# A change to a kernel

A Trainium2 kernel in raw Bass. Each change is traced through the code before it is run; then its result is given, and at the end why.

## The inputs

From the reference program:

~~~python
kernel_name = 'mk_lm_tower_d1_tok_ids1024_r4_5637e9'
~~~

The reference program's inputs, by name, type and shape:

~~~text
x: int32 [2, 1024]
L0_tok_domain_map: int32 [50257]
L0_tok_emb_table: float32 [50257, 256]
L0_tok_W_exp: float32 [8, 32, 256]
L0_tok_W_proj: float32 [8, 256, 32]
L0_attn_qkv_w: float32 [768, 256]
L0_attn_out_proj_w: float32 [256, 256]
L0_attn_out_gate_w: float32 [256, 256]
L0_attn_out_gate_b: float32 [256]
L0_attn_decay_param: float32 [8]
L0_attn_conv_w: float32 [256, 1, 4]
L0_attn_conv_b: float32 [256]
L0_attn_pw_w: float32 [256, 256]
L0_attn_gate_w: float32 [256, 512]
L0_attn_w1: float32 [704, 256]
L0_attn_w2: float32 [704, 256]
L0_attn_w3: float32 [256, 704]
L0_attn_norm1_w: float32 [256]
L0_attn_norm2_w: float32 [256]
L0_ffn_w1: float32 [256, 1024]
L0_ffn_b1: float32 [1024]
L0_ffn_w2: float32 [1024, 256]
L0_ffn_b2: float32 [256]
~~~

## The kernel

This version passes the check below. Parts that the changes do not touch are left out, as marked.

~~~python
import concourse.bass as bass
from concourse import mybir
from contextlib import ExitStack
B, T, D = 2, 1024, 256
N_DOM, EXP = 8, 32
NH = 8
KS = 4
INTER = 704
FF = 1024
P = 128
CH = 512
NC = B * T // CH
TT = CH // P
KD = D // P
HALO = KS - 1
UP = (INTER + P - 1) // P
INTER_TAIL = INTER - (UP - 1) * P
KF = FF // P
ROUND_256 = 1.5 * 2.0 ** 15
ROUND_4 = 1.5 * 2.0 ** 21
SEG = 0.25
V_NORM1, V_NORM2 = 0, KD
V_CONVW = 2 * KD
V_CONVB = V_CONVW + KD * KS
V_GATEB = V_CONVB + KD
V_DECAY = V_GATEB + KD
V_DOM = V_DECAY + KD
V_B1 = V_DOM + KD
V_EPS_LN = V_B1 + KF
V_EPS_RMS = V_EPS_LN + 1
V_LEFT = V_EPS_RMS + 1
V_RIGHT = V_LEFT + 1
V_MHALF = V_RIGHT + 1
NV = V_MHALF + 1
def lm_tower_kernel(nc, ids, emb, dommap, vec, ident, ones_in, headcols, b2bc, w_exp, w_proj, w_qkv, w_pw,
# ... lines 36 to 40 left out
    ALU = mybir.AluOpType
    ACT = mybir.ActivationFunctionType
    ctx = ExitStack()
    with ctx:
        def sb(name, shape, dt=fp32):
            return ctx.enter_context(nc.sbuf_tensor(name, shape, dt))
        def sem(name):
            return ctx.enter_context(nc.semaphore(name))
# ... lines 49 to 51 left out
        ones = sb("ones", [P, P])
# ... lines 53 to 61 left out
        wf2 = sb("wf2", [P, KF, D])
# ... lines 63 to 66 left out
        wf1_hi, wf1_lo = sb("wf1_hi", [P, KD, FF], fp32r), sb("wf1_lo", [P, KD, FF], fp32r)
# ... lines 68 to 74 left out
        h0_kept = sb("h0_kept", [P, TT * D])
# ... lines 76 to 82 left out
        x_hi, x_lo = sb("x_hi", [P, KD, CH], fp32r), sb("x_lo", [P, KD, CH], fp32r)
# ... lines 84 to 110 left out
        zsq = sact
        msz = sb("msz", [P, 2, TT])
        diag = sb("diag", [P, TT, P])
        h1 = sb("h1", [P, TT * D])
# ... lines 115 to 117 left out
        nn = sb("nn", [P, TT * D])
        h2 = nn[:, :].rearrange("p (m n) -> p m n", m=KD)
        ring = sb("ring", [P, 10, CH])
        xq, seg, gl, gr, dx = (ring[:, 2 * i:2 * i + 2, :] for i in range(5))
# ... lines 122 to 128 left out
        pa = [ctx.enter_context(nc.psum_tensor(f"pa{i}", [P, CH], fp32)) for i in range(4)]
        pf = [ctx.enter_context(nc.psum_tensor(f"pf{i}", [P, CH], fp32)) for i in range(4)]
# ... lines 131 to 155 left out
        msz_ok = sem("msz_ok")
# ... lines 157 to 189 left out
        h1_ok = sem("h1_ok")
# ... lines 191 to 200 left out
        attn_ok = sem("attn_ok")
# ... lines 202 to 209 left out
        act3_ok = sem("act3_ok")
        sact_ok = sem("sact_ok")
        nT_ps = sem("nT_ps")
        nT_hi_ok = sem("nT_hi_ok")
# ... lines 214 to 224 left out
        yT_ps = sem("yT_ps")
# ... lines 226 to 238 left out
        mixed_ok = sem("mixed_ok")
# ... lines 240 to 244 left out
        nT_lo_ok = sem("nT_lo_ok")
        hid_ps = sem("hid_ps")
        xq_ok = sem("xq_ok")
        hq_ok = sem("hq_ok")
        out_ps = sem("out_ps")
# ... lines 250 to 254 left out
        def col(j, n=1):
            return vecs[:, j:j + n]
        def col4(j):
            return vecs[:, j:j + 1].broadcast_to([P, TT])
        def flat(w):
            return w[:, :, :].rearrange("p k n -> p (k n)")
        def as32(x):
            return x.bitcast(fp32)
        def wait_prev(eng, s, n, c):
            if not isinstance(c, int):
                eng.wait_ge(s, c * n)
            elif c > 0:
                eng.wait_ge(s, c * n)
        def up_bank(j):
            return 2 * ((j + 1) % 2)
# ... lines 270 to 307 left out
            def inverse_root(dst, src, done):
                nc.gpsimd.tensor_tensor(dst, src, col4(V_MHALF), ALU.pow).then_inc(done, 1)
# ... lines 310 to 322 left out
            def key_value(c):
                for m in range(KD):
                    pool.wait_ge(kk_ok, 2 * c + m + 1)
                    pool.wait_ge(vv_ok, 2 * c + m + 1)
                    nc.gpsimd.tensor_tensor(kv[:, m, :], kk[:, m, :], vv[:, m, :], ALU.mult).then_inc(kv_ok, 1)
            def z_norm(c):
                pool.wait_ge(msz_ok, c + 1)
                wait_prev(pool, diag_ok, TT, c)
                inverse_root(msz[:, 1, :], msz[:, 0, :], rz_ok)
            def ln2(c):
                pool.wait_ge(mv2_ok, 3 * c + 3)
                wait_prev(pool, nn_ok, TT, c)
                inverse_root(rs2[:, :], mv2[:, :, 2], rstd2_ok)
            def slope(c, g):
                pool.wait_ge(gelu_ok, 2 * KF * c + 2 * g + 2)
                nc.gpsimd.tensor_tensor(gr[:, g % 2, :], gr[:, g % 2, :], gl[:, g % 2, :], ALU.subtract).then_inc(dg_ok, 1)
                pool.wait_ge(dg_ok, KF * c + g + 1)
                pool.wait_ge(dx_ok, KF * c + g + 1)
                nc.gpsimd.tensor_tensor(dx[:, g % 2, :], dx[:, g % 2, :], gr[:, g % 2, :], ALU.mult).then_inc(dxg_ok, 1)
# ... lines 342 to 371 left out
        def _(act):
            def copy_psum(dst, src, done, scale=1.0):
                nc.scalar.activation(dst, src, ACT.Copy, scale=scale).then_inc(done, 1)
            def token_in(c):
                wait_prev(act, glma_ok, 2, c)
                for m in range(KD):
                    act.wait_ge(baseT_ps, 2 * c + m + 1)
                    copy_psum(baseT[:, m, :], pa[m][:, :], baseT_ok)
                act.wait_ge(dom_ps, c + 1)
                copy_psum(dom_rows[:, :], pa[2][:, :], dom_rows_ok)
            def rms_scale(c):
                act.wait_ge(rms1_ok, c + 1)
                for t in range(TT):
                    act.wait_ge(y_ok, TT * c + t + 1)
                    nc.scalar.activation(hn[:, t * D:(t + 1) * D], y[:, t * D:(t + 1) * D], ACT.Copy, scale=rs1[:, 3, t:t + 1]
                                         ).then_inc(hn_ok, 1)
            def norm_in(c):
                act.wait_ge(halo_in, c + 1)
                wait_prev(act, lma_ok, 2, c)
                for m in range(KD):
                    act.wait_ge(hnT_ps, 2 * c + m + 1)
                    nc.scalar.activation(x_hi[:, m, :], pa[m][:, :], ACT.Copy, scale=col(V_NORM1 + m)).then_inc(hn_hi_ok, 1)
                    nc.scalar.activation(hnT[:, m, HALO:], pa[m][:, :], ACT.Copy, scale=col(V_NORM1 + m)).then_inc(hnT_ok, 1)
            def keys_in(c):
                wait_prev(act, gomv_ok, 2, c)
                for m in range(KD):
                    act.wait_ge(k_ps, 2 * c + m + 1)
                    nc.scalar.activation(kneg[:, m, :], pa[2 + m][:, :], ACT.Relu, scale=-1.0).then_inc(kneg_ok, 1)
                for m in range(KD):
                    act.wait_ge(kneg_ok, 2 * c + m + 1)
                    nc.scalar.activation(kneg[:, m, :], kneg[:, m, :], ACT.Exp, scale=-1.0).then_inc(kexp_ok, 1)
            def values_queries_in(c):
                for m in range(KD):
                    act.wait_ge(v_ps, 2 * c + m + 1)
                    copy_psum(vv[:, m, :], pa[m][:, :], vv_ok)
                for m in range(KD):
                    act.wait_ge(q_ps, 2 * c + m + 1)
                    nc.scalar.activation(qneg[:, m, :], pa[2 + m][:, :], ACT.Relu, scale=-1.0).then_inc(qneg_ok, 1)
                for m in range(KD):
                    act.wait_ge(qneg_ok, 2 * c + m + 1)
                    nc.scalar.activation(qneg[:, m, :], qneg[:, m, :], ACT.Exp, scale=-1.0).then_inc(qexp_ok, 1)
            def conv_tanh(c):
                for m in range(KD):
                    act.wait_ge(conv_step, 2 * KS * c + KD * (KS - 1) + m + 1)
                    nc.scalar.activation(conv[:, m, :], conv2[:, m, :], ACT.Tanh, scale=0.5).then_inc(tconv_ok, 1)
            def keep_h0(c):
                wait_prev(act, h1_ok, 2, c)
                act.wait_ge(h0_ok, 2 * c + 2)
                nc.scalar.activation(h0_kept[:, :], h0[:, :], ACT.Copy).then_inc(kept_ok, 1)
            def local_out(c):
                for m in range(KD):
                    act.wait_ge(local_ps, 2 * c + m + 1)
                    copy_psum(local[:, m, :], pa[m][:, :], local_ok, scale=0.5)
            def widen(c):
                act.wait_ge(rden_ok, c + 1)
                act.wait_ge(state_out, 2 * c + 1)
                nc.scalar.activation(rden_wide[:, :, :].rearrange("p m n -> p (m n)").rearrange("p (h e) -> p h e", e=D // NH),
                                     dens[:, 1, :].unsqueeze(2).broadcast_to([P, TT * NH, D // NH]), ACT.Copy
                                     ).then_inc(wide_ok, 1)
            def gate_tanh(c):
                for m in range(KD):
                    act.wait_ge(gate_ps, 2 * c + m + 1)
                    nc.scalar.activation(gate[:, m, :], pa[m][:, :], ACT.Tanh, scale=0.5, bias=half_gateb[:, m:m + 1]
                                         ).then_inc(gate_ok, 1)
            def attn_out(c):
                for m in range(KD):
                    act.wait_ge(attn_ps, 2 * c + m + 1)
                    copy_psum(attn[:, m, :], pa[2 + m][:, :], attn_ok)
            def mix_tanh(c):
                for m in range(KD):
                    act.wait_ge(mix_ps, 2 * c + m + 1)
                    nc.scalar.activation(gmix[:, m, :], pa[m][:, :], ACT.Tanh, scale=0.5).then_inc(gmix_ok, 1)
            def z_square(c):
                for m in range(KD):
                    act.wait_ge(z_ok, 2 * c + m + 1)
                    nc.scalar.activation(zsq[:, m, :], z[:, m, :], ACT.Square).then_inc(zsq_ok, 1)
                act.wait_ge(ms_ps, c + 1)
                nc.scalar.activation(msz[:, 0, :], pf[3][:, 0:TT], ACT.Identity, scale=1.0 / D, bias=col(V_EPS_RMS)).then_inc(msz_ok, 1)
            def z_split(c):
                for m in range(KD):
                    act.wait_ge(h2_ok, 2 * c + m + 1)
                    nc.scalar.activation(x_hi[:, m, :], h2[:, m, :], ACT.Copy).then_inc(h2_hi_ok, 1)
            def up_silu(c, j):
                act.wait_ge(up_ps, UP * c + j + 1)
                if j >= 2:
                    act.wait_ge(act3_ok, UP * c + j - 1)
                w = P if j < UP - 1 else INTER_TAIL
                nc.scalar.activation(sact[0:w, j % 2, :], pf[up_bank(j)][0:w, :], ACT.Silu).then_inc(sact_ok, 1)
            def n_in(c):
                for m in range(KD):
                    act.wait_ge(nT_ps, 2 * c + m + 1)
                    copy_psum(x_hi[:, m, :], pf[2 + m][:, :], nT_hi_ok)
            def gelu_ends(c, g):
                act.wait_ge(seg_ok, KF * c + g + 1)
                if g >= 2:
                    act.wait_ge(yq_ok, KF * c + g - 1)
                else:
                    wait_prev(act, yq_ok, KF, c)
                nc.scalar.activation(gl[:, g % 2, :], seg[:, g % 2, :], ACT.Gelu, bias=col(V_LEFT)).then_inc(gelu_ok, 1)
                nc.scalar.activation(gr[:, g % 2, :], seg[:, g % 2, :], ACT.Gelu, bias=col(V_RIGHT)).then_inc(gelu_ok, 1)
            act.wait_ge(ld_vec, 16)
            nc.scalar.activation(decay[:, :], col(V_DECAY, KD), ACT.Sigmoid).then_inc(decay_sig, 1)
            nc.scalar.activation(half_gateb[:, :], col(V_GATEB, KD), ACT.Copy, scale=0.5).then_inc(half_ok, 1)
            act.wait_ge(ld_qkv, 16)
            nc.scalar.activation(flat(wqkv_hi), stage_qkv, ACT.Copy).then_inc(qkv_hi_ok, 1)
            token_in(0)
            act.wait_ge(ld_f1, 16)
            nc.scalar.activation(flat(wf1_hi), stage_f1, ACT.Copy).then_inc(f1_hi_ok, 1)
            rms_scale(0)
            keep_h0(0)
# ... lines 482 to 495 left out
            with act.Fori(1, NC) as c:
                f = c - 1
                token_in(c)
                for j in range(4):
                    up_silu(f, j)
                rms_scale(c)
                for j in range(4, UP):
                    up_silu(f, j)
                norm_in(c)
                conv_tanh(c)
                keys_in(c)
# ... lines 507 to 511 left out
                gelu_ends(f, 0)
                gelu_ends(f, 1)
                gelu_ends(f, 2)
                gelu_ends(f, 3)
                gate_tanh(c)
                gelu_ends(f, 4)
                gelu_ends(f, 5)
                attn_out(c)
                gelu_ends(f, 6)
                gelu_ends(f, 7)
                mix_tanh(c)
                z_square(c)
                z_split(c)
            last = NC - 1
            for j in range(UP):
                up_silu(last, j)
# ... lines 528 to 531 left out
        def _(dve):
            def doms(c):
                dve.wait_ge(got, 32 * TT * (c + 1))
                wait_prev(dve, dom_ps, 1, c)
                nc.vector.tensor_copy(dom_cols[:, :, :], dom_now[:, :].unsqueeze(2).broadcast_to([P, TT, P])
                                      ).then_inc(dom_cols_ok, 1)
            def mask(c):
                dve.wait_ge(dom_rows_ok, c + 1)
                for m in range(KD):
                    dve.wait_ge(exp_ps, 2 * c + m + 1)
                    nc.vector.scalar_tensor_tensor(masked[:, m, :], dom_rows[:, :], col(V_DOM + m), pa[m][:, :],
                                                   ALU.is_equal, ALU.mult).then_inc(masked_ok, 1)
            def moments(bn, mv, c, stats, part, done):
                dve.wait_ge(stats, (TT + 1) * (c + 1))
                nc.vector.tensor_tensor(mv[:, :, 3], bn[:, :, 1], bn[:, :, 4], ALU.subtract).then_inc(part, 1)
                nc.vector.tensor_tensor(mv[:, :, 0], bn[:, :, 1], bn[:, :, 4], ALU.add).then_inc(part, 1)
                nc.vector.tensor_tensor(mv[:, :, 1], bn[:, :, 2], bn[:, :, 5], ALU.add).then_inc(part, 1)
                dve.wait_ge(part, 4 * c + 1)
                nc.vector.scalar_tensor_tensor(mv[:, :, 3], mv[:, :, 3], 0.25, mv[:, :, 3], ALU.mult, ALU.mult).then_inc(part, 1)
# ... lines 551 to 571 left out
            def token_norm(c):
                wait_prev(dve, yT_ps, 2, c)
                wait_prev(dve, hn_ok, TT, c)
                dve.wait_ge(rstd1_ok, c + 1)
                for t in range(TT):
                    nc.vector.tensor_scalar(y[:, t * D:(t + 1) * D], h0[:, t * D:(t + 1) * D], mv1[:, t, 0:1], rs1[:, 0, t:t + 1],
                                            ALU.subtract, ALU.mult).then_inc(y_ok, 1)
            def norm_split(c):
                for m in range(KD):
                    dve.wait_ge(hn_hi_ok, 2 * c + m + 1)
                    dve.wait_ge(hnT_ok, 2 * c + m + 1)
                    nc.vector.tensor_tensor(x_lo[:, m, :], hnT[:, m, HALO:], as32(x_hi[:, m, :]), ALU.subtract).then_inc(hn_lo_ok, 1)
# ... lines 584 to 596 left out
            def conv_silu(c):
                for m in range(KD):
                    dve.wait_ge(tconv_ok, 2 * c + m + 1)
                    nc.vector.scalar_tensor_tensor(sconv[:, m, :], conv[:, m, :], 1.0, conv2[:, m, :], ALU.add, ALU.mult
                                                   ).then_inc(sconv_ok, 1)
            def keys(c):
                for m in range(KD):
                    dve.wait_ge(kexp_ok, 2 * c + m + 1)
                    nc.vector.scalar_tensor_tensor(kk[:, m, :], pa[2 + m][:, :], 1.0, kneg[:, m, :],
                                                   ALU.add, ALU.max).then_inc(kk_ok, 1)
                nc.vector.tensor_copy(state[:, :], states[:, bass.ds(c, 1), :].rearrange("p a s -> p (a s)")).then_inc(state_in, 1)
                dve.wait_ge(state_in, c + 1)
            def queries(c):
                for m in range(KD):
                    dve.wait_ge(qexp_ok, 2 * c + m + 1)
                    nc.vector.scalar_tensor_tensor(qq[:, m, :], pa[2 + m][:, :], 1.0, qneg[:, m, :],
                                                   ALU.add, ALU.max).then_inc(qq_ok, 1)
            def scans(c, run, src, m, s):
                nc.vector.tensor_tensor_scan(run[:, m, :], decay[:, m:m + 1].broadcast_to([P, CH]), src[:, m, :],
                                             state[:, s:s + 1], ALU.mult, ALU.add).then_inc(scan_ok, 1)
            def key_scans(c):
                for m in range(KD):
                    dve.wait_ge(kk_ok, 2 * c + m + 1)
                    scans(c, ks_run, kk, m, m)
            def query_keys(c):
                for m in range(KD):
                    dve.wait_ge(qq_ok, 2 * c + m + 1)
                    dve.wait_ge(scan_ok, 4 * c + m + 1)
                    nc.vector.tensor_tensor(qks[:, m, :], qq[:, m, :], ks_run[:, m, :], ALU.mult).then_inc(qks_ok, 1)
                nc.vector.tensor_copy(states[:, bass.ds(c + B, 1), 0:KD].rearrange("p a s -> p (a s)"), ks_run[:, :, CH - 1]
                                      ).then_inc(state_out, 1)
            def value_scans(c):
                for m in range(KD):
                    dve.wait_ge(kv_ok, 2 * c + m + 1)
                    scans(c, kv_run, kv, m, KD + m)
                for m in range(KD):
                    dve.wait_ge(scan_ok, 4 * c + KD + m + 1)
                    nc.vector.tensor_tensor(o[:, m, :], qq[:, m, :], kv_run[:, m, :], ALU.mult).then_inc(onum_ok, 1)
                nc.vector.tensor_copy(states[:, bass.ds(c + B, 1), KD:2 * KD].rearrange("p a s -> p (a s)"), kv_run[:, :, CH - 1]
                                      ).then_inc(state_out, 1)
            def denominators(c):
                dve.wait_ge(den_ps, c + 1)
                nc.vector.tensor_scalar(dens[:, 0, :], pa[2][:, 0:TT * NH], 1e-6, None, ALU.max).then_inc(den_ok, 1)
                dve.wait_ge(den_ok, c + 1)
                nc.vector.reciprocal(dens[:, 1, :], dens[:, 0, :]).then_inc(rden_ok, 1)
            def normalise(c):
                for m in range(KD):
                    dve.wait_ge(rdenT_ps, 2 * c + m + 1)
                    dve.wait_ge(onum_ok, 2 * c + m + 1)
                    nc.vector.tensor_tensor(o[:, m, :], o[:, m, :], pa[2 + m][:, :], ALU.mult).then_inc(o_ok, 1)
                for m in range(KD):
                    dve.wait_ge(o_ok, 2 * c + m + 1)
                    nc.vector.tensor_tensor(o2[:, m, :], o[:, m, :], vv[:, m, :], ALU.subtract).then_inc(omv_ok, 1)
            def gated(c):
                for m in range(KD):
                    dve.wait_ge(gate_ok, 2 * c + m + 1)
                    dve.wait_ge(omv_ok, 2 * c + m + 1)
                    nc.vector.scalar_tensor_tensor(gate[:, m, :], gate[:, m, :], 1.0, o2[:, m, :], ALU.add, ALU.mult
                                                   ).then_inc(gomv_ok, 1)
                for m in range(KD):
                    dve.wait_ge(gomv_ok, 2 * c + m + 1)
                    nc.vector.scalar_tensor_tensor(o2[:, m, :], gate[:, m, :], 0.5, vv[:, m, :], ALU.mult, ALU.add
                                                   ).then_inc(o2_ok, 1)
            def local_less_attn(c):
                for m in range(KD):
                    dve.wait_ge(attn_ok, 2 * c + m + 1)
                    nc.vector.tensor_tensor(mixed[:, m, :], local[:, m, :], attn[:, m, :], ALU.subtract).then_inc(lma_ok, 1)
            def mix(c):
                for m in range(KD):
                    dve.wait_ge(yT_ps, 2 * c + m + 1)
                    nc.vector.tensor_tensor(z[:, m, :], pa[2 + m][:, :], attn[:, m, :], ALU.add).then_inc(mixed_ok, 1)
                for m in range(KD):
                    dve.wait_ge(gmix_ok, 2 * c + m + 1)
                    dve.wait_ge(lma_ok, 2 * c + m + 1)
                    nc.vector.scalar_tensor_tensor(mixed[:, m, :], gmix[:, m, :], 1.0, mixed[:, m, :], ALU.add, ALU.mult
                                                   ).then_inc(glma_ok, 1)
                for m in range(KD):
                    dve.wait_ge(glma_ok, 2 * c + m + 1)
                    dve.wait_ge(mixed_ok, 2 * c + m + 1)
                    nc.vector.scalar_tensor_tensor(z[:, m, :], mixed[:, m, :], 0.5, z[:, m, :], ALU.mult, ALU.add
                                                   ).then_inc(z_ok, 1)
            def z_diagonal(c):
                dve.wait_ge(rz_ok, c + 1)
                for t in range(TT):
                    nc.vector.tensor_scalar(diag[:, t, :], idents[:, :], msz[:, 1, t:t + 1], None, ALU.mult).then_inc(diag_ok, 1)
            def z_norm(c):
                dve.wait_ge(rz_ps, c + 1)
                wait_prev(dve, nT_ps, 2, c)
                for m in range(KD):
                    nc.vector.scalar_tensor_tensor(h2[:, m, :], z[:, m, :], col(V_NORM2 + m), pf[2][:, :],
                                                   ALU.mult, ALU.mult).then_inc(h2_ok, 1)
            def z_split(c):
                for m in range(KD):
                    dve.wait_ge(h2_hi_ok, 2 * c + m + 1)
                    nc.vector.tensor_tensor(x_lo[:, m, :], h2[:, m, :], as32(x_hi[:, m, :]), ALU.subtract).then_inc(h2_lo_ok, 1)
            def up_gate(c, j):
                w = P if j < UP - 1 else INTER_TAIL
                dve.wait_ge(sact_ok, UP * c + j + 1)
                nc.vector.tensor_tensor(act3[0:w, j, :], pf[up_bank(j) + 1][0:w, :], sact[0:w, j % 2, :], ALU.mult
                                        ).then_inc(act3_ok, 1)
            def residual_norm(c):
                wait_prev(dve, stored, 16, c)
                for i in range(2):
                    cut = slice(2 * i * D, 2 * (i + 1) * D)
                    dve.wait_ge(ffn_ps, 2 * c + i + 1)
                    nc.vector.tensor_tensor(h1[:, cut], pf[i][:, :], h0_kept[:, cut], ALU.add).then_inc(h1_ok, 1)
                dve.wait_ge(h1_ok, 2 * c + 2)
                nc.vector.tensor_copy(seen[:, 1:2], h1[:, 0:1]).then_inc(bn2_ok, 1)
                for t in range(TT):
                    nc.vector.bn_stats(bn2[:, t, :], h1[:, t * D:(t + 1) * D]).then_inc(bn2_ok, 1)
                moments(bn2, mv2, c, bn2_ok, part2_ok, mv2_ok)
            def ln2(c):
                dve.wait_ge(rstd2_ok, c + 1)
                for t in range(TT):
                    nc.vector.tensor_scalar(nn[:, t * D:(t + 1) * D], h1[:, t * D:(t + 1) * D], mv2[:, t, 0:1],
                                            rs2[:, t:t + 1], ALU.subtract, ALU.mult).then_inc(nn_ok, 1)
            def n_split(c):
                for m in range(KD):
                    dve.wait_ge(nT_hi_ok, 2 * c + m + 1)
                    nc.vector.tensor_tensor(x_lo[:, m, :], pf[2 + m][:, :], as32(x_hi[:, m, :]), ALU.subtract).then_inc(nT_lo_ok, 1)
            def segment(c, g):
                dve.wait_ge(hid_ps, KF * c + g + 1)
                if g >= 2:
                    dve.wait_ge(dx_ok, KF * c + g - 1)
                else:
                    wait_prev(dve, fino_ok, 2, c)
                nc.vector.tensor_scalar(xq[:, g % 2, :], pf[g % 4][:, :], col(V_B1 + g), ROUND_256, ALU.add, ALU.add
                                        ).then_inc(xq_ok, 1)
                dve.wait_ge(xq_ok, KF * c + g + 1)
                if g >= 2:
                    dve.wait_ge(gelu_ok, 2 * KF * c + 2 * (g - 1))
                else:
                    wait_prev(dve, gelu_ok, 2 * KF, c)
                nc.vector.tensor_scalar(seg[:, g % 2, :], xq[:, g % 2, :], -(ROUND_256 + SEG / 2), ROUND_4, ALU.add, ALU.add
                                        ).then_inc(seg_ok, 1)
                dve.wait_ge(seg_ok, KF * c + g + 1)
                if g >= 2:
                    dve.wait_ge(hq_ok, KF * c + g - 1)
                else:
                    wait_prev(dve, hq_ok, KF, c)
                nc.vector.scalar_tensor_tensor(dx[:, g % 2, :], seg[:, g % 2, :], ROUND_256 - ROUND_4, xq[:, g % 2, :],
                                               ALU.add, ALU.subtract).then_inc(dx_ok, 1)
            def interpolate(c, g):
                dve.wait_ge(dxg_ok, KF * c + g + 1)
                nc.vector.scalar_tensor_tensor(dx[:, g % 2, :], dx[:, g % 2, :], -1.0 / SEG, gl[:, g % 2, :],
                                               ALU.mult, ALU.add).then_inc(yq_ok, 1)
                dve.wait_ge(yq_ok, KF * c + g + 1)
                nc.vector.tensor_scalar(hq[:, g, :], dx[:, g % 2, :], ROUND_256, ROUND_256, ALU.add, ALU.subtract
                                        ).then_inc(hq_ok, 1)
            def final(c, i):
                cut = slice(2 * i * D, 2 * (i + 1) * D)
                dve.wait_ge(out_ps, 2 * c + i + 1)
                dve.wait_ge(dx_ok, KF * c + KF)
                nc.vector.tensor_tensor(fin[:, cut], pf[i][:, :], b2_sb[:, :], ALU.add).then_inc(fin_ok, 1)
                dve.wait_ge(fin_ok, 2 * c + i + 1)
                nc.vector.tensor_scalar(fin[:, cut], fin[:, cut], ROUND_256, ROUND_256, ALU.add, ALU.subtract
                                        ).then_inc(finq_ok, 1)
                dve.wait_ge(finq_ok, 2 * c + i + 1)
                nc.vector.tensor_tensor(fin_o[:, cut], fin[:, cut], h1[:, cut], ALU.add).then_inc(fino_ok, 1)
            dve.wait_ge(ld_tok, 48)
            nc.vector.tensor_copy(ident16[:, :], idents[:, :]).then_inc(ident16_ok, 1)
# ... lines 758 to 775 left out
            dve.wait_ge(up_hi_ok, 1)
            nc.vector.tensor_tensor(flat(wup_lo), stage_up, as32(flat(wup_hi)), ALU.subtract).then_inc(up_lo_ok, 1)
            normalise(0)
            gated(0)
            local_less_attn(0)
            mix(0)
            z_diagonal(0)
            z_norm(0)
            z_split(0)
            dve.wait_ge(ld_f2, 32)
            with dve.Fori(1, NC) as c:
# ... lines 787 to 811 left out
                normalise(c)
                interpolate(f, 0)
                segment(f, 2)
                interpolate(f, 1)
                segment(f, 3)
                interpolate(f, 2)
                segment(f, 4)
                gated(c)
                interpolate(f, 3)
                segment(f, 5)
                interpolate(f, 4)
                segment(f, 6)
                local_less_attn(c)
                interpolate(f, 5)
                segment(f, 7)
                interpolate(f, 6)
                interpolate(f, 7)
                mix(c)
                z_diagonal(c)
                final(f, 0)
                z_norm(c)
                z_split(c)
                final(f, 1)
            last = NC - 1
            for j in range(UP):
                up_gate(last, j)
# ... lines 838 to 848 left out
        def _(pe):
            def product(ps, w, m, x, kt, done):
                for k in range(kt):
                    mm = nc.tensor.matmul(ps[:, :], w[:, k, m * P:(m + 1) * P], x[:, k, :], start=(k == 0), stop=(k == kt - 1))
                mm.then_inc(done, 1)
            def split_product(ps, w_hi, w_lo, col0, width=P):
                parts = ((w_lo, x_hi), (w_hi, x_lo), (w_hi, x_hi))
                for i, (w, x) in enumerate(parts):
                    for k in range(KD):
                        mm = nc.tensor.matmul(ps[0:width, :], w[:, k, col0:col0 + width], x[:, k, :],
                                              start=(i == 0 and k == 0), stop=(i == 2 and k == KD - 1))
                return mm
            def transposed(ps, x, m, done):
                for t in range(TT):
                    tr = nc.tensor.transpose(ps[:, t * P:(t + 1) * P], x[:, t * D + m * P:t * D + (m + 1) * P], idents[:, :])
                tr.then_inc(done, 1)
            def token_in(c):
                pe.wait_ge(got, 32 * TT * (c + 1))
                wait_prev(pe, gmix_ok, 2, c)
                for m in range(KD):
                    transposed(pa[m], base, m, baseT_ps)
                pe.wait_ge(dom_cols_ok, c + 1)
                wait_prev(pe, mixed_ok, 2, c)
                for t in range(TT):
                    mm = nc.tensor.matmul(pa[2][:, t * P:(t + 1) * P], dom_cols[:, t, :], ident16[:, :], start=True, stop=True)
                mm.then_inc(dom_ps, 1)
            def expand(c):
                pe.wait_ge(baseT_ok, 2 * c + 2)
                for m in range(KD):
                    product(pa[m], wexp, m, baseT, KD, exp_ps)
            def correct(c):
                pe.wait_ge(masked_ok, 2 * c + 2)
                for t in range(TT):
                    for k in range(KD):
                        mm = nc.tensor.matmul(pa[t // 2][:, (t % 2) * D:(t % 2 + 1) * D], masked[:, k, t * P:(t + 1) * P],
                                              wproj[:, k, :], start=(k == 0), stop=(k == KD - 1))
                    if t % 2:
                        mm.then_inc(corr_ps, 1)
            def norm_in(c):
                pe.wait_ge(hn_ok, TT * c + TT)
                for m in range(KD):
                    transposed(pa[m], hn, m, hnT_ps)
            def heads_in(c):
                pe.wait_ge(hn_lo_ok, 2 * c + 2)
                pe.wait_ge(hn_hi_ok, 2 * c + 2)
                pe.wait_ge(dom_rows_ok, c + 1)
                for m in range(KD):
                    split_product(pa[2 + m], wqkv_hi, wqkv_lo, (KD + m) * P).then_inc(k_ps, 1)
                for m in range(KD):
                    split_product(pa[m], wqkv_hi, wqkv_lo, (2 * KD + m) * P).then_inc(v_ps, 1)
                for m in range(KD):
                    pe.wait_ge(kk_ok, 2 * c + m + 1)
                    split_product(pa[2 + m], wqkv_hi, wqkv_lo, m * P).then_inc(q_ps, 1)
            def local_mix(c):
                pe.wait_ge(sconv_ok, 2 * c + 2)
                for m in range(KD):
                    pe.wait_ge(vv_ok, 2 * c + m + 1)
                    product(pa[m], wpw, m, sconv, KD, local_ps)
            def head_sums(c):
                pe.wait_ge(qks_ok, 2 * c + 2)
                for t in range(TT):
                    for m in range(KD):
                        mm = nc.tensor.matmul(pa[2][:, t * NH:(t + 1) * NH], qks[:, m, t * P:(t + 1) * P], head_cols[:, m, :],
                                              start=(m == 0), stop=(m == KD - 1))
                mm.then_inc(den_ps, 1)
            def head_scales(c):
                pe.wait_ge(wide_ok, c + 1)
                wide = rden_wide[:, :, :].rearrange("p m n -> p (m n)")
                for m in range(KD):
                    transposed(pa[2 + m], wide, m, rdenT_ps)
            def out_gate(c):
                pe.wait_ge(o_ok, 2 * c + 2)
                for m in range(KD):
                    pe.wait_ge(local_ok, 2 * c + m + 1)
                    product(pa[m], wgate, m, o, KD, gate_ps)
            def out_proj(c):
                pe.wait_ge(o2_ok, 2 * c + 2)
                for m in range(KD):
                    product(pa[2 + m], wout, m, o2, KD, attn_ps)
            def mix_gate(c):
                pe.wait_ge(attn_ok, 2 * c + 2)
                for m in range(KD):
                    for k in range(2 * KD):
                        x = local if k < KD else attn
                        mm = nc.tensor.matmul(pa[m][:, :], wmix[:, k, m * P:(m + 1) * P], x[:, k % KD, :],
                                              start=(k == 0), stop=(k == 2 * KD - 1))
                    mm.then_inc(mix_ps, 1)
                for m in range(KD):
                    transposed(pa[2 + m], y, m, yT_ps)
            def z_square_sum(c):
                pe.wait_ge(zsq_ok, 2 * c + 2)
                wait_prev(pe, xq_ok, KF, c)
                for t in range(TT):
                    for k in range(KD):
                        mm = nc.tensor.matmul(pf[3][:, t:t + 1], zsq[:, k, t * P:(t + 1) * P], ones[:, 0:1],
                                              start=(k == 0), stop=(k == KD - 1))
                mm.then_inc(ms_ps, 1)
            def z_scale(c):
                pe.wait_ge(diag_ok, TT * c + TT)
                nc.tensor.matmul(pf[2][:, :], ones[:, :], diag[:, :, :].rearrange("p t n -> p (t n)"), start=True, stop=True
                                 ).then_inc(rz_ps, 1)
            def up(c, j):
                if j == 0:
                    pe.wait_ge(h2_lo_ok, 2 * c + 2)
                    pe.wait_ge(h2_hi_ok, 2 * c + 2)
                if j == 1:
                    wait_prev(pe, fin_ok, 2, c)
                if j >= 2:
                    pe.wait_ge(act3_ok, UP * c + j - 1)
                i = up_bank(j)
                split_product(pf[i], wup_hi, wup_lo, j * P)
                split_product(pf[i + 1], wup_hi, wup_lo, UP * P + j * P).then_inc(up_ps, 1)
            def down(c):
                pe.wait_ge(act3_ok, UP * c + UP)
                for t in range(TT):
                    ps = pf[t // 2]
                    c0 = (t % 2) * D
                    for j in range(UP):
                        w = P if j < UP - 1 else INTER_TAIL
                        nc.tensor.matmul(ps[:, c0:c0 + D], act3[0:w, j, t * P:(t + 1) * P], w3[0:w, j, :],
                                         start=(j == 0), stop=False)
                    for m in range(KD):
                        mm = nc.tensor.matmul(ps[:, c0 + m * P:c0 + (m + 1) * P], z[:, m, t * P:(t + 1) * P], idents[:, :],
                                              start=False, stop=(m == KD - 1))
                    if t % 2:
                        mm.then_inc(ffn_ps, 1)
            def n_in(c):
                pe.wait_ge(nn_ok, TT * c + TT)
                for m in range(KD):
                    transposed(pf[2 + m], nn, m, nT_ps)
            def hidden(c, g):
                if g == 0:
                    pe.wait_ge(nT_hi_ok, 2 * c + 2)
                    pe.wait_ge(nT_lo_ok, 2 * c + 2)
                if g >= 4:
                    pe.wait_ge(xq_ok, KF * c + g - 3)
                split_product(pf[g % 4], wf1_hi, wf1_lo, g * P).then_inc(hid_ps, 1)
            def ff_out(c, t):
                pe.wait_ge(hq_ok, KF * c + KF)
                for g in range(KF):
                    mm = nc.tensor.matmul(pf[t // 2][:, (t % 2) * D:(t % 2 + 1) * D], hq[:, g, t * P:(t + 1) * P],
                                          wf2[:, g, :], start=(g == 0), stop=(g == KF - 1))
                if t % 2:
                    mm.then_inc(out_ps, 1)
            pe.wait_ge(ld_tok, 48)
            pe.wait_ge(ident16_ok, 1)
            token_in(0)
            expand(0)
            correct(0)
            norm_in(0)
            pe.wait_ge(qkv_lo_ok, 1)
# ... lines 1000 to 1003 left out
            head_scales(0)
            out_gate(0)
            out_proj(0)
            mix_gate(0)
            z_square_sum(0)
            z_scale(0)
            pe.wait_ge(up_lo_ok, 1)
# ... lines 1011 to 1013 left out
            with pe.Fori(1, NC) as c:
                f = c - 1
                token_in(c)
                up(f, 0)
                expand(c)
                up(f, 1)
                up(f, 2)
                correct(c)
# ... lines 1022 to 1030 left out
                hidden(f, 1)
                head_scales(c)
                hidden(f, 2)
                hidden(f, 3)
                out_gate(c)
                hidden(f, 4)
                hidden(f, 5)
                out_proj(c)
                hidden(f, 6)
                hidden(f, 7)
                mix_gate(c)
                ff_out(f, 0)
                z_square_sum(c)
                ff_out(f, 1)
                z_scale(c)
                ff_out(f, 2)
                ff_out(f, 3)
            last = NC - 1
            for j in range(UP):
                up(last, j)
            down(last)
            n_in(last)
            for g in range(KF):
                hidden(last, g)
            for t in range(TT):
                ff_out(last, t)
def kernel(**inputs):
    import numpy as np
    import concourse.bacc as bacc
    from concourse.bass_utils import run_bass_kernel_spmd
    a = {k: np.ascontiguousarray(v) for k, v in inputs.items()}
    def rows(w):
        k, n = w.shape
        kt = (k + P - 1) // P
        full = np.zeros((kt * P, n), w.dtype)
        full[:k] = w
        return np.ascontiguousarray(full.reshape(kt, P, n).transpose(1, 0, 2))
    def cols(v):
        return v.reshape(-1, P).T
    f32 = np.float32
    vec = np.zeros((P, NV), f32)
    vec[:, V_NORM1:V_NORM1 + KD] = cols(a["L0_attn_norm1_w"])
    vec[:, V_NORM2:V_NORM2 + KD] = cols(a["L0_attn_norm2_w"])
    vec[:, V_CONVW:V_CONVW + KD * KS] = a["L0_attn_conv_w"].reshape(KD, P, KS).transpose(1, 0, 2).reshape(P, KD * KS)
    vec[:, V_CONVB:V_CONVB + KD] = cols(a["L0_attn_conv_b"])
    vec[:, V_GATEB:V_GATEB + KD] = cols(a["L0_attn_out_gate_b"])
    vec[:, V_DECAY:V_DECAY + KD] = cols(np.repeat(a["L0_attn_decay_param"], D // NH))
    vec[:, V_DOM:V_DOM + KD] = cols(np.arange(N_DOM * EXP) // EXP)
    vec[:, V_B1:V_B1 + KF] = cols(a["L0_ffn_b1"])
    vec[:, V_EPS_LN] = 1e-5
    vec[:, V_EPS_RMS] = 1e-6
    vec[:, V_LEFT] = -ROUND_4
    vec[:, V_RIGHT] = SEG - ROUND_4
    vec[:, V_MHALF] = -0.5
    arrays = {
        "ids": a["x"].reshape(B, T // CH, TT, P).transpose(3, 1, 0, 2).reshape(P, NC * TT),
        "emb": a["L0_tok_emb_table"],
        "dommap": a["L0_tok_domain_map"].reshape(-1, 1),
        "vec": vec,
        "ident": np.eye(P, dtype=f32),
        "ones_in": np.ones((P, P), f32),
        "headcols": rows((np.arange(D)[:, None] // (D // NH) == np.arange(NH)[None, :]).astype(f32)),
        "b2bc": np.broadcast_to(np.tile(a["L0_ffn_b2"], 2), (P, 2 * D)),
        "w_exp": rows(a["L0_tok_W_exp"].reshape(N_DOM * EXP, D).T),
        "w_proj": rows(a["L0_tok_W_proj"].transpose(0, 2, 1).reshape(N_DOM * EXP, D)),
        "w_qkv": rows(a["L0_attn_qkv_w"].T),
        "w_pw": rows(a["L0_attn_pw_w"].T),
        "w_gate": rows(a["L0_attn_out_gate_w"].T),
        "w_out": rows(a["L0_attn_out_proj_w"].T),
        "w_mix": rows(a["L0_attn_gate_w"].T),
        "w_up": np.concatenate([rows(np.pad(a[w].T, ((0, 0), (0, UP * P - INTER)))) for w in ("L0_attn_w1", "L0_attn_w2")], 2),
        "w_3": rows(a["L0_attn_w3"].T),
        "w_f1": rows(a["L0_ffn_w1"]),
        "w_f2": rows(a["L0_ffn_w2"]),
    }
    arrays = {k: np.ascontiguousarray(v) for k, v in arrays.items()}
    nc = bacc.Bacc("TRN2", target_bir_lowering=False, num_devices=1)
    args = [nc.dram_tensor(k, v.shape, mybir.dt.from_np(v.dtype), kind="ExternalInput").ap() for k, v in arrays.items()]
    out = nc.dram_tensor("out", (NC, P, TT * D), mybir.dt.float32, kind="ExternalOutput").ap()
    lm_tower_kernel(nc, *args, out)
    r = run_bass_kernel_spmd(nc, [arrays], core_ids=[0])
    got = r.results[0]["out"].reshape(T // CH, B, P, TT, D)
    return np.ascontiguousarray(got.transpose(1, 0, 3, 2, 4).reshape(B, T, D))
~~~

## The check

Each version is built for the chip and then run in the instruction-level simulator with its race detector on. The run must end, and the outputs must be finite and agree with the reference within bounds. A version can fail by a data race, a semaphore race, a deadlock, NaN or inf, wrong values, a read of memory that it has not written, or a refusal by the build. The simulator fills memory that was never written with NaN and refuses most reads of bytes that still belong to an earlier tile.

## Change 1, to the kernel above

~~~diff
--- before.py
+++ after.py
@@ -446,7 +446,7 @@
                     act.wait_ge(z_ok, 2 * c + m + 1)
                     nc.scalar.activation(zsq[:, m, :], z[:, m, :], ACT.Square).then_inc(zsq_ok, 1)
                 act.wait_ge(ms_ps, c + 1)
-                nc.scalar.activation(msz[:, 0, :], pf[3][:, 0:TT], ACT.Identity, scale=1.0 / D, bias=col(V_EPS_RMS)).then_inc(msz_ok, 1)
+                nc.scalar.activation(msz[:, 0, :], pa[2][:, 0:TT], ACT.Identity, scale=1.0 / D, bias=col(V_EPS_RMS)).then_inc(msz_ok, 1)
             def z_split(c):
                 for m in range(KD):
                     act.wait_ge(h2_ok, 2 * c + m + 1)
@@ -460,7 +460,7 @@
             def n_in(c):
                 for m in range(KD):
                     act.wait_ge(nT_ps, 2 * c + m + 1)
-                    copy_psum(x_hi[:, m, :], pf[2 + m][:, :], nT_hi_ok)
+                    copy_psum(x_hi[:, m, :], pf[m][:, :], nT_hi_ok)
             def gelu_ends(c, g):
                 act.wait_ge(seg_ok, KF * c + g + 1)
                 if g >= 2:
@@ -496,11 +496,10 @@
             with act.Fori(1, NC) as c:
                 f = c - 1
                 token_in(c)
-                for j in range(4):
+                for j in range(5):
                     up_silu(f, j)
                 rms_scale(c)
-                for j in range(4, UP):
-                    up_silu(f, j)
+                up_silu(f, UP - 1)
                 norm_in(c)
                 conv_tanh(c)
                 keys_in(c)
@@ -512,15 +511,15 @@
                 gelu_ends(f, 0)
                 gelu_ends(f, 1)
                 gelu_ends(f, 2)
+                gate_tanh(c)
                 gelu_ends(f, 3)
-                gate_tanh(c)
                 gelu_ends(f, 4)
+                attn_out(c)
                 gelu_ends(f, 5)
-                attn_out(c)
                 gelu_ends(f, 6)
-                gelu_ends(f, 7)
                 mix_tanh(c)
                 z_square(c)
+                gelu_ends(f, 7)
                 z_split(c)
             last = NC - 1
             for j in range(UP):
@@ -661,10 +660,12 @@
                 for m in range(KD):
                     dve.wait_ge(attn_ok, 2 * c + m + 1)
                     nc.vector.tensor_tensor(mixed[:, m, :], local[:, m, :], attn[:, m, :], ALU.subtract).then_inc(lma_ok, 1)
-            def mix(c):
-                for m in range(KD):
+            def y_plus_attn(c):
+                for m in range(KD):
+                    dve.wait_ge(attn_ok, 2 * c + m + 1)
                     dve.wait_ge(yT_ps, 2 * c + m + 1)
                     nc.vector.tensor_tensor(z[:, m, :], pa[2 + m][:, :], attn[:, m, :], ALU.add).then_inc(mixed_ok, 1)
+            def mix(c):
                 for m in range(KD):
                     dve.wait_ge(gmix_ok, 2 * c + m + 1)
                     dve.wait_ge(lma_ok, 2 * c + m + 1)
@@ -683,7 +684,7 @@
                 dve.wait_ge(rz_ps, c + 1)
                 wait_prev(dve, nT_ps, 2, c)
                 for m in range(KD):
-                    nc.vector.scalar_tensor_tensor(h2[:, m, :], z[:, m, :], col(V_NORM2 + m), pf[2][:, :],
+                    nc.vector.scalar_tensor_tensor(h2[:, m, :], z[:, m, :], col(V_NORM2 + m), pa[3][:, :],
                                                    ALU.mult, ALU.mult).then_inc(h2_ok, 1)
             def z_split(c):
                 for m in range(KD):
@@ -699,7 +700,7 @@
                 for i in range(2):
                     cut = slice(2 * i * D, 2 * (i + 1) * D)
                     dve.wait_ge(ffn_ps, 2 * c + i + 1)
-                    nc.vector.tensor_tensor(h1[:, cut], pf[i][:, :], h0_kept[:, cut], ALU.add).then_inc(h1_ok, 1)
+                    nc.vector.tensor_tensor(h1[:, cut], pf[2 + i][:, :], h0_kept[:, cut], ALU.add).then_inc(h1_ok, 1)
                 dve.wait_ge(h1_ok, 2 * c + 2)
                 nc.vector.tensor_copy(seen[:, 1:2], h1[:, 0:1]).then_inc(bn2_ok, 1)
                 for t in range(TT):
@@ -713,14 +714,14 @@
             def n_split(c):
                 for m in range(KD):
                     dve.wait_ge(nT_hi_ok, 2 * c + m + 1)
-                    nc.vector.tensor_tensor(x_lo[:, m, :], pf[2 + m][:, :], as32(x_hi[:, m, :]), ALU.subtract).then_inc(nT_lo_ok, 1)
+                    nc.vector.tensor_tensor(x_lo[:, m, :], pf[m][:, :], as32(x_hi[:, m, :]), ALU.subtract).then_inc(nT_lo_ok, 1)
             def segment(c, g):
                 dve.wait_ge(hid_ps, KF * c + g + 1)
                 if g >= 2:
                     dve.wait_ge(dx_ok, KF * c + g - 1)
                 else:
                     wait_prev(dve, fino_ok, 2, c)
-                nc.vector.tensor_scalar(xq[:, g % 2, :], pf[g % 4][:, :], col(V_B1 + g), ROUND_256, ALU.add, ALU.add
+                nc.vector.tensor_scalar(xq[:, g % 2, :], pf[2 + g % 2][:, :], col(V_B1 + g), ROUND_256, ALU.add, ALU.add
                                         ).then_inc(xq_ok, 1)
                 dve.wait_ge(xq_ok, KF * c + g + 1)
                 if g >= 2:
@@ -778,6 +779,7 @@
             normalise(0)
             gated(0)
             local_less_attn(0)
+            y_plus_attn(0)
             mix(0)
             z_diagonal(0)
             z_norm(0)
@@ -812,25 +814,26 @@
                 normalise(c)
                 interpolate(f, 0)
                 segment(f, 2)
+                gated(c)
                 interpolate(f, 1)
                 segment(f, 3)
                 interpolate(f, 2)
                 segment(f, 4)
-                gated(c)
+                local_less_attn(c)
+                y_plus_attn(c)
                 interpolate(f, 3)
                 segment(f, 5)
                 interpolate(f, 4)
                 segment(f, 6)
-                local_less_attn(c)
+                mix(c)
                 interpolate(f, 5)
                 segment(f, 7)
+                z_diagonal(c)
                 interpolate(f, 6)
-                interpolate(f, 7)
-                mix(c)
-                z_diagonal(c)
-                final(f, 0)
                 z_norm(c)
                 z_split(c)
+                interpolate(f, 7)
+                final(f, 0)
                 final(f, 1)
             last = NC - 1
             for j in range(UP):
@@ -867,8 +870,9 @@
                 wait_prev(pe, gmix_ok, 2, c)
                 for m in range(KD):
                     transposed(pa[m], base, m, baseT_ps)
+            def domains(c):
                 pe.wait_ge(dom_cols_ok, c + 1)
-                wait_prev(pe, mixed_ok, 2, c)
+                wait_prev(pe, msz_ok, 1, c)
                 for t in range(TT):
                     mm = nc.tensor.matmul(pa[2][:, t * P:(t + 1) * P], dom_cols[:, t, :], ident16[:, :], start=True, stop=True)
                 mm.then_inc(dom_ps, 1)
@@ -925,6 +929,10 @@
                 pe.wait_ge(o2_ok, 2 * c + 2)
                 for m in range(KD):
                     product(pa[2 + m], wout, m, o2, KD, attn_ps)
+            def y_back(c):
+                for m in range(KD):
+                    pe.wait_ge(attn_ok, 2 * c + m + 1)
+                    transposed(pa[2 + m], y, m, yT_ps)
             def mix_gate(c):
                 pe.wait_ge(attn_ok, 2 * c + 2)
                 for m in range(KD):
@@ -933,24 +941,22 @@
                         mm = nc.tensor.matmul(pa[m][:, :], wmix[:, k, m * P:(m + 1) * P], x[:, k % KD, :],
                                               start=(k == 0), stop=(k == 2 * KD - 1))
                     mm.then_inc(mix_ps, 1)
-                for m in range(KD):
-                    transposed(pa[2 + m], y, m, yT_ps)
             def z_square_sum(c):
                 pe.wait_ge(zsq_ok, 2 * c + 2)
-                wait_prev(pe, xq_ok, KF, c)
                 for t in range(TT):
                     for k in range(KD):
-                        mm = nc.tensor.matmul(pf[3][:, t:t + 1], zsq[:, k, t * P:(t + 1) * P], ones[:, 0:1],
+                        mm = nc.tensor.matmul(pa[2][:, t:t + 1], zsq[:, k, t * P:(t + 1) * P], ones[:, 0:1],
                                               start=(k == 0), stop=(k == KD - 1))
                 mm.then_inc(ms_ps, 1)
             def z_scale(c):
                 pe.wait_ge(diag_ok, TT * c + TT)
-                nc.tensor.matmul(pf[2][:, :], ones[:, :], diag[:, :, :].rearrange("p t n -> p (t n)"), start=True, stop=True
+                nc.tensor.matmul(pa[3][:, :], ones[:, :], diag[:, :, :].rearrange("p t n -> p (t n)"), start=True, stop=True
                                  ).then_inc(rz_ps, 1)
             def up(c, j):
                 if j == 0:
                     pe.wait_ge(h2_lo_ok, 2 * c + 2)
                     pe.wait_ge(h2_hi_ok, 2 * c + 2)
+                    wait_prev(pe, xq_ok, KF, c)
                 if j == 1:
                     wait_prev(pe, fin_ok, 2, c)
                 if j >= 2:
@@ -959,12 +965,15 @@
                 split_product(pf[i], wup_hi, wup_lo, j * P)
                 split_product(pf[i + 1], wup_hi, wup_lo, UP * P + j * P).then_inc(up_ps, 1)
             def down(c):
-                pe.wait_ge(act3_ok, UP * c + UP)
-                for t in range(TT):
-                    ps = pf[t // 2]
+                for t in range(TT):
+                    ps = pf[2 + t // 2]
                     c0 = (t % 2) * D
                     for j in range(UP):
                         w = P if j < UP - 1 else INTER_TAIL
+                        if t == 0 and j == 0:
+                            pe.wait_ge(act3_ok, UP * c + UP - 1)
+                        if t == 0 and j == UP - 1:
+                            pe.wait_ge(act3_ok, UP * c + UP)
                         nc.tensor.matmul(ps[:, c0:c0 + D], act3[0:w, j, t * P:(t + 1) * P], w3[0:w, j, :],
                                          start=(j == 0), stop=False)
                     for m in range(KD):
@@ -975,24 +984,25 @@
             def n_in(c):
                 pe.wait_ge(nn_ok, TT * c + TT)
                 for m in range(KD):
-                    transposed(pf[2 + m], nn, m, nT_ps)
+                    transposed(pf[m], nn, m, nT_ps)
             def hidden(c, g):
                 if g == 0:
                     pe.wait_ge(nT_hi_ok, 2 * c + 2)
                     pe.wait_ge(nT_lo_ok, 2 * c + 2)
-                if g >= 4:
-                    pe.wait_ge(xq_ok, KF * c + g - 3)
-                split_product(pf[g % 4], wf1_hi, wf1_lo, g * P).then_inc(hid_ps, 1)
-            def ff_out(c, t):
-                pe.wait_ge(hq_ok, KF * c + KF)
-                for g in range(KF):
+                if g >= 2:
+                    pe.wait_ge(xq_ok, KF * c + g - 1)
+                split_product(pf[2 + g % 2], wf1_hi, wf1_lo, g * P).then_inc(hid_ps, 1)
+            def ff_out(c, g):
+                pe.wait_ge(hq_ok, KF * c + g + 1)
+                for t in range(TT):
                     mm = nc.tensor.matmul(pf[t // 2][:, (t % 2) * D:(t % 2 + 1) * D], hq[:, g, t * P:(t + 1) * P],
-                                          wf2[:, g, :], start=(g == 0), stop=(g == KF - 1))
-                if t % 2:
-                    mm.then_inc(out_ps, 1)
+                                          wf2[:, g, :], start=(g == 0 and t % 2 == 0), stop=(g == KF - 1 and t % 2 == 1))
+                    if g == KF - 1 and t % 2:
+                        mm.then_inc(out_ps, 1)
             pe.wait_ge(ld_tok, 48)
             pe.wait_ge(ident16_ok, 1)
             token_in(0)
+            domains(0)
             expand(0)
             correct(0)
             norm_in(0)
@@ -1004,6 +1014,7 @@
             head_scales(0)
             out_gate(0)
             out_proj(0)
+            y_back(0)
             mix_gate(0)
             z_square_sum(0)
             z_scale(0)
@@ -1015,6 +1026,7 @@
                 f = c - 1
                 token_in(c)
                 up(f, 0)
+                domains(c)
                 expand(c)
                 up(f, 1)
                 up(f, 2)
@@ -1031,29 +1043,36 @@
                 hidden(f, 1)
                 head_scales(c)
                 hidden(f, 2)
+                out_gate(c)
+                ff_out(f, 0)
                 hidden(f, 3)
-                out_gate(c)
+                out_proj(c)
+                ff_out(f, 1)
                 hidden(f, 4)
+                y_back(c)
+                ff_out(f, 2)
+                mix_gate(c)
                 hidden(f, 5)
-                out_proj(c)
+                ff_out(f, 3)
                 hidden(f, 6)
+                z_square_sum(c)
+                ff_out(f, 4)
                 hidden(f, 7)
-                mix_gate(c)
-                ff_out(f, 0)
-                z_square_sum(c)
-                ff_out(f, 1)
                 z_scale(c)
-                ff_out(f, 2)
-                ff_out(f, 3)
+                ff_out(f, 5)
+                ff_out(f, 6)
+                ff_out(f, 7)
             last = NC - 1
             for j in range(UP):
                 up(last, j)
             down(last)
             n_in(last)
+            hidden(last, 0)
+            hidden(last, 1)
             for g in range(KF):
-                hidden(last, g)
-            for t in range(TT):
-                ff_out(last, t)
+                if g + 2 < KF:
+                    hidden(last, g + 2)
+                ff_out(last, g)
 def kernel(**inputs):
     import numpy as np
     import concourse.bacc as bacc
~~~

### Trace

1. The diff, in order.
- ACT `z_square` reads `pa[2][:, 0:TT]` instead of `pf[3]`; ACT `n_in` reads `pf[m]` instead of `pf[2 + m]`.
- ACT loop: `up_silu` 0..4 before `rms_scale(c)`, then 5. `gate_tanh` and `attn_out` move earlier, and `gelu_ends(f, 7)` moves after `z_square`.
- DVE: `mix` splits into `y_plus_attn` (new `attn_ok` wait) and `mix`. `z_norm` reads `pa[3]`, `residual_norm` reads `pf[2 + i]`, `n_split` reads `pf[m]`, `segment` reads `pf[2 + g % 2]`. The loop is reordered.
- PE: `domains` splits from `token_in`, waiting on `msz_ok` instead of `mixed_ok`. `y_back` splits from `mix_gate`. `z_square_sum` and `z_scale` use pa2 and pa3 and drop the `xq_ok` wait, which goes to `up` j=0. `down` uses pf2 and pf3 with a split `act3_ok` wait. `n_in` uses pf0 and pf1, `hidden` pf2 and pf3. `ff_out` runs per g with one `start` per bank. Loop and epilogue are reordered.

2. pf2/pf3 over one chunk. `up_bank` gives j=0,2,4 banks 2,3 and j=1,3,5 banks 0,1. `down` first writes pf2 after `act3_ok, UP * c + UP - 1`, which is five gates, so j=4 has been read out of pf2/pf3. The operand `act3[.., 5, ..]` is used only after `UP * c + UP`. Each t finishes its group before the next `start` clears the bank's bits. `residual_norm` reads pf2 and pf3 after `ffn_ps`; `hidden(f, 0)` writes pf2 only after nT, which derives from h1. Closed.

3. `hidden(g)` for g>=2 waits `xq_ok` for g-1 segments, so segment g-2, the last reader of bank 2 + g%2, is done: g=2 needs 1, g=7 needs 6. The next chunk's `up(f, 0)` writes pf2/pf3 after `wait_prev(pe, xq_ok, KF, c)` with f, hence 8f, which is every segment of chunk f-1. At f=0 it is zero, and nothing earlier uses these banks now.

4. pf0/pf1. `n_in` writes them after nn, behind `down`'s full `act3_ok` wait. `ff_out(f, 0)` writes after `hidden(f, 0)` waited for both `nT_hi_ok` and `nT_lo_ok`, the two readers. `up(f, 1)` still waits `fin_ok` 2f, so the previous result was read. Closed.

5. Does one `start` per bank give right sums in `ff_out`? At g=0, t=0 has `start` and clears the whole 2 KiB bank's bits. t=1 without it meets clear bits in columns 256..511 and overwrites. For g=1..7 both halves add. The Trainium skill's PSUM page gives exactly this idiom for groups on disjoint columns. No other matmul writes pf0/pf1 between these calls, because `hidden` is on pf2/pf3 and the z products on pa2/pa3. `out_ps` rises at g=7 for t=1 and t=3, twice a chunk, matching `final`'s `2 * c + i + 1`.

6. pa2/pa3. `y_back` writes pa[2 + m] after `attn_ok` m+1, so ACT's read is over. `z_square_sum` writes pa2 after `zsq_ok`, which follows `z_ok`, which follows the `mixed_ok` wait in `mix`: the DVE read of both banks is complete. `z_scale` on pa3 follows in PE order. `domains(c)` writes pa2 after `msz_ok >= c`, the ACT read. The next pa3 writer is `heads_in`; `up(f, 0)` before it has waited `h2_lo_ok`, past the pa3 read in `z_norm`. Closed.

7. Does `z_split(c)` overwrite `x_hi` while `hidden(f, 7)` reads it? PE order is `hidden(f, 7)`, then `z_scale(c)`, whose `rz_ps` gates h2 and then `x_hi`. The TensorE page says matmuls complete in program order, so the overwrite is later. `zsq` aliases `sact`: all gates of f precede `mix` on DVE, and the next `up_silu` comes after ACT's `ms_ps` wait.

8. z is now written earlier. Its old value is read by `down(f)`, which must precede `hidden(f, 0)` on PE, and `y_plus_attn` waits `yT_ps`, issued after `hidden(f, 4)`. y has been ready on PE since `hn_ok` in `norm_in`. Closed.

9. Can `up_silu(f, 4)` before `rms_scale(c)` block? `norm_in(c)` on PE waits for `rms_scale`, so `up(f, 4)` must precede it. The PE lines 1022 to 1030 are left out and number nine. They must hold up 3, 4, 5, `norm_in`, `heads_in`, `local_mix`, `head_sums`, `down`, `n_in` and `hidden(f, 0)`: ten calls, which fit only with a two-line loop over up. The passing order needs up 3 before `norm_in`, so the loop precedes it whole. `up_silu(4)` needs only gates 0..2, and gates 0..3 had to precede `norm_split` already. No cycle.

10. Loop interlock, c=1, f=0. After segments 0 and 1, `head_scales` frees `normalise`; interp 0, seg 2 (hidden 2), then `gated` needs `gate_tanh`, which needs gelu 2 and `out_gate`: met. Interp 1 feeds `ff_out` 1; seg 3 and seg 4 have hidden 3 and 4 ahead of their blocking `ff_out` 2. `attn_out` needs gelu 4, whose `yq_ok` wait is interp 2: met. `y_back` frees `y_plus_attn`. Interp 3 frees `ff_out` 3, then hidden 6. `mix` needs gelu 6 and `mix_gate`, both reachable.

11. `z_diagonal` waits for the pool's inverse root. The pool's loop is left out, but the old DVE order needed slope 7 before `mix`, so the pool runs slope 7 before `z_norm`. Slope 7 needs seg 7 and gelu 7. Gelu 7 follows `z_square` and waits only for interp 5. Hidden 7 needs `ff_out` 4 and seg 5. All precede `z_diagonal` on DVE, so no wait loops back; interp 6, `z_norm`, `z_split` and interp 7 then release `ff_out` 6 and 7 and `final`.

12. Epilogue: PE runs hidden 0, 1, then hidden g+2, `ff_out` g. Segment g+2 on DVE already waits `hq_ok` of g, so interp g lies behind at most segment g+1, whose hidden product is issued before `ff_out(g)`. `gather`, `moments`, `token_norm`, `token_stats` and `conv_taps` are partly left out; the moves change none of their operands.

13. New operands are legal: ACT and DVE read one PSUM tensor each, and PE writes stay within one bank. The riskiest access is `ff_out`'s t=1 write without `start`; the t=0 `start` in the same bank closes it. The next risk is a wait cycle through left-out pool lines, closed as far as the old order forces them. The forecast is a pass.

Verdict before the run: it passes the check (chance of passing: 85 in 100).

### Result

The version passed the check.

## Why change 1 passed

A near version failed with a data race:

~~~text
PsumBankConflict: PSUM bank conflict (core 0): Activation READ(pf2) and the earlier PE WRITE(pf2) both use PSUM bank 6, partitions 0-31, and nothing orders them: the earlier instruction is PE instruction #1136 and engine Activation is only synchronized with PE instructions through #1120.
Prior Instruction I-2254 :  PE Matmult out=[dt.float32@pf2_set:[[512, 128], [1, 256]]] in=[dt.float32@w3_set+768:[[1536, 128], [1, 256]], dt.float32@hq_set+1536:[[4096, 128], [1, 128]]] start_tensor_calc=False stop_tensor_calc=False tile_size=(128, 128) tile_position=(0, 0) 
[cut]
~~~

From that version to this one:

~~~diff
--- before.py
+++ after.py
@@ -971,6 +971,8 @@
                     for j in range(UP):
                         w = P if j < UP - 1 else INTER_TAIL
-                        if t == 0 and j >= UP - 2:
-                            pe.wait_ge(act3_ok, UP * c + j + 1)
+                        if t == 0 and j == 0:
+                            pe.wait_ge(act3_ok, UP * c + UP - 1)
+                        if t == 0 and j == UP - 1:
+                            pe.wait_ge(act3_ok, UP * c + UP)
                         nc.tensor.matmul(ps[:, c0:c0 + D], act3[0:w, j, t * P:(t + 1) * P], w3[0:w, j, :],
                                          start=(j == 0), stop=False)
~~~

The tightest spot is `down`, which now writes `pf[2 + t // 2]`, the banks that `up_bank` gives to j=0, 2 and 4. `up_silu(f, 4)` reads `pf[2]` on ACT and `up_gate(f, 4)` reads `pf[3]` on DVE. In the epilogue, where `down(last)` follows `up(last, j)` directly, only `if j >= 2: pe.wait_ge(act3_ok, UP * c + j - 1)` in `up` has been met by then; at j=5 it gives 6c+4, that is gates 0 to 3.

The line that keeps it right is `if t == 0 and j == 0: pe.wait_ge(act3_ok, UP * c + UP - 1)`. Five gates include j=4, and gate 4 waits for `sact_ok`, so both reads are complete before the first write. The last product waits for `UP * c + UP`, since it reads `act3` row 5.

The near version waited only at `j >= UP - 2`, so products j=0 to 3 went into pf2 with gate 4 open. The message names ACT `READ(pf2)` against a PE matmul writing pf2 from `w3` at element 768 and 128-column operands at 1536 with row stride 4096; 768 is j=3 of 256 columns, the last product before that wait. The reader is likely `up_silu` j=4.

The deciding rule is the message's: one bank, same partitions, two engines, no order. The skill's PSUM page agrees. In the kernel before the change, `down` waited for `UP * c + UP` first and used pf0 and pf1.

The trace in hindsight. The forecast was right. Step 2 decided it: five gates put j=4's reads before the first write to pf2, exactly what the near version lacked. Step 5's single `start` per bank also holds by the skill's PSUM page. No step's conclusion is false, but step 11 says that gelu 7 waits only for interp 5: `gelu_ends` also waits on `seg_ok` for segment 7, which `z_diagonal` follows on DVE as well. Step 9 inferred the order of PE lines that are left out, and step 11 inferred the pool's order from the old DVE loop; the passing run shows only that the actual orders do not deadlock in the simulator. Chip behaviour was not run.

To carry over. When a PSUM product moves to other banks or its opening wait is split, check that the wait before its first write covers every earlier reader of the new bank, not only the producers of its operands.
